# A change to a kernel

A Trainium2 kernel in Tile. Each change is traced through the code before it is run; then its result is given, and at the end why.

## The kernel

This version passes the check below. Parts that the changes do not touch are left out, as marked.

~~~python
import math
from contextlib import ExitStack
import concourse.bass as bass
import concourse.tile as tile
from concourse import bass_isa, mybir
from concourse._compat import with_exitstack
from concourse.masks import make_identity
F32 = mybir.dt.float32
BF16 = mybir.dt.bfloat16
I32 = mybir.dt.int32
AF = mybir.ActivationFunctionType
ALU = mybir.AluOpType
AX = mybir.AxisListType
ET = mybir.EngineType
PSUM = bass.MemoryType.PSUM
DRAM = bass.MemoryType.DRAM
P = 128
N = 3125
D = 256
NB = 25
NP = NB * P
LAST = N - (NB - 1) * P
BB = 5
E = 50000
EP, EC = 125, 400
NC = 391
NS = 416
G = 4
NE = 8
ES = 56
DX = D + 4
# ... lines 32 to 34 left out
LOW = -1e30
QS = NS // 4
RS = 16
NR = 40
# ... lines 39 to 46 left out
def bc(ap, shape):
    idx, full = [], []
    own = list(ap.shape)
    for n in shape:
        if n is None:
            idx.append(slice(None))
            full.append(own.pop(0))
        else:
            idx.append(None)
            full.append(n)
    assert not own
    return ap[tuple(idx)].to_broadcast(full)
class Net:
    def __init__(self, ctx, tc, a, out):
# ... lines 61 to 63 left out
        self.dram = ctx.enter_context(tc.tile_pool(name="dram", bufs=1, space=DRAM))
        self.ident = c.tile([P, P], F32, name="ident")
        make_identity(nc, self.ident)
        self.cols = c.tile([P, P], F32, name="cols")
        nc.gpsimd.iota(self.cols, pattern=[[1, P]], base=0, channel_multiplier=0,
                       allow_small_or_imprecise_dtypes=True)
        self.row = c.tile([P, 1], F32, name="row")
        nc.gpsimd.iota(self.row, pattern=[[0, 1]], base=0, channel_multiplier=1,
                       allow_small_or_imprecise_dtypes=True)
        self.before = c.tile([P, P], F32, name="before")
        nc.vector.tensor_scalar(self.before, self.cols, self.row, None, op0=ALU.is_lt)
        self.earlier = c.tile([P, P], F32, name="earlier")
        nc.vector.tensor_scalar(self.earlier, self.cols, self.row, None, op0=ALU.is_gt)
        self.real = c.tile([P, 1], F32, name="real")
        nc.vector.tensor_scalar(self.real, self.row, float(LAST), None, op0=ALU.is_lt)
        self.low = c.tile([P, NE, NE], F32, name="low")
        nc.gpsimd.iota(self.low, pattern=[[1, NE], [-1, NE]], base=0, channel_multiplier=0,
                       allow_small_or_imprecise_dtypes=True)
        nc.vector.tensor_scalar(self.low, self.low, 0.0, None, op0=ALU.is_gt)
        self.first = c.tile([P, NE], F32, name="first")
        nc.gpsimd.iota(self.first, pattern=[[NP, NE]], base=1, channel_multiplier=0,
                       allow_small_or_imprecise_dtypes=True)
        self.ones = c.tile([P, P], F32, name="ones")
# ... lines 87 to 94 left out
        nc.gpsimd.iota(self.goes, pattern=[[P, NB], [NP, 2]], base=0, channel_multiplier=1,
                       allow_small_or_imprecise_dtypes=True)
# ... lines 97 to 100 left out
    def pool(self, name, bufs, space=None, side=None):
        more = {} if space is None else dict(space=space)
        return self.tc.tile_pool(name=name, bufs=bufs, side=side, reuse_waits="tile", **more)
# ... lines 104 to 113 left out
    def rows(self, pool, name):
        w = self.a[name]
        n = w.shape[-1]
        t = pool.tile([P, n], F32, name=name + "_rows")
        self.nc.sync.dma_start(t, bass.AP(tensor=w.tensor, offset=w.offset, ap=[[0, P], [1, n]]))
        return t
    def edges(self):
        nc, tc, c = self.nc, self.tc, self.ec
        self.src = c.tile([P, NS], I32, name="src")
        self.dl = c.tile([P, NS], F32, name="dl")
        self.ew = c.tile([P, NS], F32, name="ew")
        self.blk = c.tile([1, NS], I32, name="blk")
        self.gathers = c.tile([1, 1], I32, name="gathers")
# ... lines 127 to 136 stand in the diff
            nc.sync.dma_start(dst, self.a["dst"])
            nxt = p.tile([EP, EC], I32, name="nxt")
            flat = self.a["dst"].rearrange("p c -> (p c)")
# ... lines 140 to 142 left out
            srcs = p.tile([EP, EC], I32, name="srcs")
            nc.sync.dma_start(srcs, self.a["src"])
            ws = p.tile([EP, EC], F32, name="ws")
# ... lines 146 to 176 left out
        with self.pool("slot", 1, side="right") as p, self.pool("slot_ps", 1, PSUM) as ps:
            fl = p.tile([1, 2, NC], F32, name="fl")
# ... lines 179 to 225 left out
            for i in range(4):
                nc.gpsimd.indirect_dma_start(out=got[:, i, :], out_offset=None, in_=lv,
                                             in_offset=bass.IndirectOffsetOnAxis(ap=chunk[:, i:i + 1], axis=0))
            rows = p.tile([n, 3, 4, P], F32, name="rows")
# ... lines 230 to 248 left out
            for j, out in enumerate((self.src, self.dl, self.ew)):
                q = ps.tile([P, NS], F32, name="tr", bufs=2)
                for i in range(4):
                    nc.tensor.transpose(q[:, i * n:(i + 1) * n], rows[:, j, i, :], self.ident[:n, :n])
                nc.vector.tensor_copy(out, q)
            q = ps.tile([1, NS], F32, name="bt")
            for i in range(4):
                nc.tensor.matmul(q[:, i * n:(i + 1) * n], b[:, i:i + 1], self.ident[:n, :n], start=True, stop=True)
            nc.vector.tensor_copy(self.blk, q)
            self.runs(rows[:, 1], b)
# ... lines 259 to 265 stand in the diff
            nc.vector.tensor_scalar(after, dl, float(P), None, op0=ALU.is_ge)
            ends = p.tile([n, 2, 4], F32, name="ends")
            v = p.tile([n, 4, P], F32, name="v")
            nc.vector.scalar_tensor_tensor(v, before, 1000.0, dl, op0=ALU.mult, op1=ALU.add)
            nc.vector.tensor_reduce(ends[:, 0], v, axis=AX.X, op=ALU.min)
# ... lines 271 to 276 stand in the diff
            d = p.tile([n, 4, P], F32, name="d")
            nc.vector.memset(d[:, :, 0:1], 1.0)
            nc.vector.tensor_tensor(d[:, :, 1:], dl[:, :, 1:], dl[:, :, :P - 1], ALU.is_gt)
# ... lines 280 to 294 stand in the diff
            fl = p.tile([P, 2, NS], F32, name="fl2")
            for j in range(2):
                q = ps.tile([P, NS], F32, name="fl", bufs=2)
                for i in range(4):
                    nc.tensor.matmul(q[:, i * n:(i + 1) * n], wide[:, j, i, :], self.ident[:n, :n],
                                     start=True, stop=True)
                nc.scalar.copy(fl[:, j, :], q)
            first, last = fl[:NE, 0, :], fl[:NE, 1, :]
            nc.vector.memset(self.links, 1.0)
            nc.vector.tensor_tensor(self.links[:, 1, 1:], first[:, 1:], last[:, :NS - 1], ALU.not_equal)
# ... lines 305 to 335 stand in the diff
                self.pool("so_ps", 1, PSUM) as ps:
            di = p.tile([EP, EC], I32, name="di")
# ... lines 338 to 345 left out
            for b in range(nk):
                oh = p2.tile([EP, EC], F32, name="oh")
                nc.vector.tensor_scalar(oh, key, float(b), None, op0=ALU.is_equal, op1=ALU.add,
                                        accum_out=cnt[:, b:b + 1])
            after = p.tile([P, P], F32, name="after")
# ... lines 351 to 354 left out
            all_ = p.tile([P, nk], F32, name="all")
            nc.vector.tensor_copy(all_, q[:, 0, :])
            zero = p.tile([P, EC], F32, name="zero")
# ... lines 358 to 363 left out
            at = p.tile([EP, EC], F32, name="at")
            nc.vector.memset(at, 0.0)
            for b in range(nk):
                oh = p2.tile([EP, EC], F32, name="oh")
# ... lines 368 to 397 left out
        self.nc.scalar.activation(out, x, AF.Identity, bias=off[:, i:i + 1], scale=rs[:, i:i + 1])
# ... lines 399 to 406 left out
    def tok(self, q, xT, t, w, cols=slice(None), bias=None):
        nc, nk = self.nc, w.shape[1]
        if bias is not None:
            nc.tensor.matmul(q, self.ones3, bias, start=True, stop=False)
        for k in range(nk):
            nc.tensor.matmul(q, xT[:, k, t * P:(t + 1) * P], w[:, k, cols],
                             start=(k == 0 and bias is None), stop=(k == nk - 1))
    def three(self, row, out, left, parts, name):
        nc = self.nc
        for k in range(3):
            v = left if k else row
            nc.vector.tensor_copy(parts[:, k, :], v)
            if k < 2:
                nc.vector.tensor_tensor(left, v, parts[:, k, :], ALU.subtract)
        d = self.dram.tile(list(parts.shape), BF16, name=name)
        nc.sync.dma_start(d, parts)
        nc.sync.dma_start(out, d.rearrange("o k f -> (o k) f"))
        return out
# ... lines 425 to 436 left out
    def feat(self, q, xT, s, n, w, f0, more=()):
# ... lines 438 to 441 left out
    def norm_group(self, p, ps, b, keep_xn=False, each=None, turn=True):
# ... lines 443 to 457 left out
    def norm_x(self, ps=None, **how):
# ... lines 459 to 470 left out
    def one_hot(self, pool, g, cols=None, **more):
        oh = pool.tile([P, G, P], F32, name="oh", **more)
# ... lines 473 to 476 left out
        at = agg.rearrange("p t w -> p (t w)")[:, bass.ds(self.block_of(t, ET.DVE) * w, w)]
# ... lines 478 to 481 left out
    def gather_sum(self, pool, ps, table, w, agg, weighted=False, ahead=7, steps=None, cols=None):
# ... lines 483 to 485 left out
        for g in range(NS // G):
# ... lines 487 to 489 left out
                    m = pool.tile([P, n, w], F32, name="msg", bufs=ahead)
                self.gather(m[:, j % n, :], table, g * G + j)
                msg.append(m[:, j % n, :])
            if weighted and cols is not None:
                for j in range(G):
                    nc.scalar.mul(msg[j], msg[j], self.ew[:, g * G + j:g * G + j + 1])
                oh = self.one_hot(pool, g, cols, bufs=3)
            elif weighted:
                oh = pool.tile([P, G, P], F32, name="oh", bufs=3)
# ... lines 499 to 502 left out
            else:
                oh = self.one_hot(pool, g)
# ... lines 505 to 511 left out
    def sum_group(self, ps, oh, msg, w):
        n = 512 // w or 1
        out = []
        for j in range(G):
            if j % n == 0:
                q = ps.tile([P, 512], F32, name="g", bufs=4)
            r = q[:, (j % n) * w:(j % n + 1) * w]
# ... lines 519 to 525 stand in the diff
        M = nh * H
        lo, hi = ((self.lo_rows, self.hi_rows), (self.lo2_rows, self.hi2_rows))[kk - 1]
        rows = self.dram.tile([H, NS, P], F32, name=f"terms{H}")
        BG, LG = 1, 2
        tab = self.dram.tile([NP, H], F32, name=f"tab{H}")
        nc.sync.dma_start(tab.rearrange("(t p) h -> p t h", p=P), al)
        with self.pool("st", 1) as p, self.pool("st2", 2) as p2, \
# ... lines 533 to 546 left out
            dl = self.dl[:, 3 * QS:]
# ... lines 548 to 550 left out
            own = p.tile([P, 1], I32, name="own")
# ... lines 552 to 555 left out
            mine = p.tile([P, 1], F32, name="mine")
            nc.vector.tensor_copy(mine, own)
            head = p.tile([P, 1], F32, name="head")
# ... lines 559 to 572 left out
            def look_up(g):
                lw, hw = wide(lo, g, P, "lw"), wide(hi, g, M, "hw")
                oh = p2.tile([P, kk, G * P], BF16, name="ohl")
# ... lines 576 to 583 left out
            def select(g, hw, q):
                pr = p2.tile([P, G * P], F32, name="pr")
                picked = nc.vector.scalar_tensor_tensor(pr[:M], hw[:M], mine[:M], q[:M], op0=ALU.is_equal,
                                                        op1=ALU.mult)
                q3 = ps.tile([H, G * P], F32, name="q3")
                nc.tensor.matmul(q3, pick[:M], pr[:M], start=True, stop=True)
                if g % BG == 0:
                    self._out = p2.tile([H, BG * G * P], F32, name="outr")
                nc.scalar.copy(self._out[:, (g % BG) * G * P:(g % BG + 1) * G * P], q3)
                if g % BG == BG - 1:
# ... lines 594 to 600 stand in the diff
                part = ase[:, i * QS:(i + 1) * QS, :]
                if i < 3:
                    nc.sync.dma_start(v, rows[:, i * QS:(i + 1) * QS].rearrange("h t e -> t h e"))
                    nc.vector.tensor_tensor(v, v, bc(pen[:, i], [None, H, None]), ALU.add)
                else:
                    nc.vector.tensor_tensor(part, part, bc(far[:, 0], [None, None, H]), ALU.add)
                for h0 in range(0, H, 4):
                    q = ps.tile([P, 512], F32, name="tr")
                    for h in range(4):
                        if i < 3:
                            nc.tensor.transpose(q[:, h * QS:(h + 1) * QS], v[:, h0 + h, :], self.ident[:QS, :QS])
                        else:
                            nc.tensor.transpose(q[:QS, h * P:(h + 1) * P], part[:, :, h0 + h], self.ident)
                    if i < 3:
                        nc.scalar.copy(part[:, :, h0:h0 + 4], q[:, :4 * QS].rearrange("p (h t) -> p t h", h=4))
                    else:
# ... lines 617 to 625 stand in the diff
            for g in range(ng + 1):
                if g < ng:
# ... lines 628 to 630 left out
                done = g * G
                for i in range(2):
                    if (i + 1) * QS <= done - 3 * G < (i + 1) * QS + G:
                        scan(i)
                if g == (ng - 12 if H > 4 else ng):
                    with tc.issue_after(picked.ins):
# ... lines 637 to 709 stand in the diff
        state = {}
        heads = agg[:, :, :D].rearrange("p t (h c) -> p t h c", h=H)
        with ExitStack() as own:
            steps = side(own)
            msgs = own.enter_context(self.pool("msgs", 5))
            ps = own.enter_context(self.pool("gat_ps", 1, PSUM))
# ... lines 716 to 725 stand in the diff
                for j in range(n):
                    at = self.block_of(t0 + j, ET.Activation) * (6 * H)
                    nc.scalar.copy(rows[:, j, :], dmf[:, bass.ds(at, 6 * H)])
                state["pd", k] = pd, ohT, rows
            def look(k, i):
                pd, ohT, rows = state["pd", k]
                for j in range(i * G, (i + 1) * G):
                    nc.tensor.matmul(pd[:, j].rearrange("p s h k -> p (s h k)"), ohT[:, j, :], rows[:, j, :],
                                     start=True, stop=True)
            def weights(k):
                t0, n = k * Z * G, Z * G
# ... lines 737 to 746 stand in the diff
            def fetch(g):
                msg = msgs.tile([P, G, W], F32, name="msg")
                for j in range(G):
                    self.gather(msg[:, j, :D], htab, g * G + j)
                state["msg", g] = msg
            def scale(g):
                msg = state["msg", g]
# ... lines 754 to 762 stand in the diff
                out = []
                for j in range(G):
                    q = ps.tile([P, 512], F32, name="g", bufs=2)[:, :W]
                    nc.tensor.matmul(q, oh[:, j, :], msg[:, j, :], start=True, stop=True)
# ... lines 767 to 770 left out
            look(0, 1)
            weights(0)
# ... lines 773 to 783 stand in the diff
                    k = g // Z
                    if g % Z == 0:
# ... lines 786 to 796 left out
                    next(steps, None)
                if g < ng and during is not None:
# ... lines 799 to 824 stand in the diff
            for i in range(BB):
                nc.scalar.activation(o[:, i, :], o[:, i, :], AF.Identity, bias=off[:, i:i + 1], scale=rs[:, i:i + 1])
            between()
            nc.vector.tensor_tensor(o, o, bc(gamma, [None, BB, None]), ALU.mult)
            between()
            nc.vector.tensor_tensor(self.x[:, s], self.x[:, s], o, ALU.add)
            between()
# ... lines 832 to 845 left out
        nc.vector.tensor_reduce(m, v, axis=AX.X, op=ALU.add)
# ... lines 847 to 857 left out
    def through(self, pool, ps, wT, bd, w, own=False):
# ... lines 859 to 874 left out
    def key_values(self, mw, mp, ps, w, bias, gb, hc, bd, nb=BB):
# ... lines 876 to 886 left out
        zero = mw.tile([1, D], F32, name="zero")
# ... lines 888 to 929 left out
        nc.vector.tensor_scalar(nbv, bv, float(N), None, op0=ALU.mult)
# ... lines 931 to 945 left out
        mp = own.enter_context(self.pool("mix2", 2))
        mz = own.enter_context(self.pool("mix1", 1))
        ps = own.enter_context(self.pool("mix_ps", 2, PSUM))
        pre = "L0_mix_"
        w = self.weight(mw, pre + "w_qkv")
        bias = self.row_of_three(mw, pre + "b_kv")
# ... lines 952 to 988 left out
        pre = "L1_mix_"
# ... lines 990 to 1030 left out
    def mix2(self, mw, own):
        nc, tc = self.nc, self.tc
        mp = own.enter_context(self.pool("mix2", 2))
        mz = own.enter_context(self.pool("mix1", 1))
        ps = own.enter_context(self.pool("mix_ps", 2, PSUM))
        pre = "L2_mix_"
        w, wo = self.weight(mw, pre + "W_qkv"), self.weight(mw, pre + "W_out")
        bias, bq, bv = self.row_of_three(mw, pre + "b_qkv"), self.plain(mw, pre + "b_q"), self.plain(mw, pre + "b_v")
        fr = mw.tile([P, NB, 2], F32, name="fr")
        def steps():
            self.add_rows(mz, "L2_gnn_beta", pre + "b_out")
            self.centre(mz, w[:, :, :512], D)
            self.centre(mz, bias[0:1, None, :512], D)
            q = ps.tile([P, 512], F32, name="mm")
            for k in range(2):
# ... lines 1046 to 1052 stand in the diff
                self.three(bias[0:1, f:f + n], bias3[:, f:f + n], room()[:, :n], parts, f"qkv_b3_{f}")
            yield
            acc = ps.tile([P, 2, D], F32, name="acc", bufs=1)
            zero = mz.tile([1, 512], F32, name="zero")
            nc.vector.memset(zero, 0.0)
            nc.tensor.matmul(acc.rearrange("p k f -> p (k f)"), self.ones[0:1, :], zero, start=True, stop=False)
            tot = ps.tile([1, D], F32, name="tot", bufs=1)
            for t in range(NB):
                n = LAST if t == NB - 1 else P
                q = ps.tile([P, 512], F32, name="mm")
                self.tok(q, self.xT, t, w, slice(0, 512), bias=bias3[:, :512])
                qk = mp.tile([P, 2, D], F32, name="qk")
                s2 = mp.tile([P, 2], F32, name="s2")
# ... lines 1066 to 1111 left out
            for k in range(2):
# ... lines 1113 to 1115 left out
                nc.scalar.copy(vo[:, k, :], q)
            q = ps.tile([P, 512], F32, name="mm")[0:1, :D]
            for j in range(2):
                nc.tensor.matmul(q, bv[:, j:j + 1], wo[:, j, :], start=(j == 0), stop=(j == 1))
            bo = mz.tile([3, D], F32, name="bo")
            nc.scalar.copy(bo[0:1], q)
            parts = room().bitcast(BF16)[:, :3 * D].rearrange("o (k f) -> o k f", k=3)
# ... lines 1123 to 1129 stand in the diff
                    nc.scalar.activation(q2[:, k, :n], q, AF.Square, bias=bq[:, k:k + 1])
                yield
                for i in range(n // P):
                    t = s // P + i
                    q = ps.tile([P, 512], F32, name="mm")
                    self.tok(q[:, :D], q2, i, ko)
                    self.tok(q[:, D:], self.xT, t, vo, bias=bo3)
# ... lines 1137 to 1141 left out
    def mix3(self, mw, own, ps):
        tc = self.tc
        mp = own.enter_context(self.pool("mix2", 2))
        mz = own.enter_context(self.pool("mix1", 1))
        pre = "L3_mix_"
# ... lines 1147 to 1166 left out
        parts = pool.tile([P, 3, f], BF16, name="sp3")
# ... lines 1168 to 1174 left out
    def mixture(self, whole, mark, pre, names, kind, gate, gate_b, H, act, twice=False, affine=None):
# ... lines 1176 to 1188 left out
        def begin(own, ps=None):
# ... lines 1190 to 1249 left out
            at = r.tile([P, BB, 2], F32, name="at")
            last = r.tile([P, BB], F32, name="last")
            nc.vector.tensor_reduce(last, pos, axis=AX.X, op=ALU.max)
            both = r.tile([P, BB], F32, name="both")
# ... lines 1254 to 1287 left out
                zero = p.tile([P, NE], F32, name="zero")
# ... lines 1289 to 1309 left out
                q = few.tile([P, ES], F32, name="own")
                nc.tensor.matmul(q, self.ones[0:1, :], place, start=True, stop=True)
                own, void = (p.tile([P, ES], F32, name=n) for n in ("own", "void"))
# ... lines 1313 to 1411 left out
        nc.vector.tensor_reduce(m, lg, axis=AX.X, op=ALU.max)
# ... lines 1413 to 1419 left out
        nc.vector.tensor_reduce(s, e, axis=AX.X, op=ALU.add)
        if guard:
            none = pool.tile([P, nb], F32, name="none")
# ... lines 1423 to 1428 left out
        other, own = bc(v, [None, None, n, None]), bc(v, [None, None, None, n])
# ... lines 1430 to 1436 left out
        nc.vector.tensor_reduce(sel, gt, axis=AX.X, op=ALU.add)
# ... lines 1438 to 1451 left out
                zeros = pool.tile([P, DX], F32, name="zeros")
# ... lines 1453 to 1480 left out
        pre = f"L1_gnn_c{i}_"
        w1, w2 = self.weight(pool, pre + "w1"), self.weight(pool, pre + "w2")
        b1, b2 = self.three_of(pool, pre + "b1"), self.plain(pool, pre + "b2")
        g, be = self.plain(pool, pre + "g"), self.plain(pool, pre + "b")
        tab = self.dram.tile([NP, D], F32, name=pre + "tab")
        agg = pool.tile([P, NB, D], F32, name="agg")
# ... lines 1487 to 1533 left out
            self.rooms = c.tile([P, NR, 2 * NB], BF16, name="rooms")
# ... lines 1535 to 1592 left out
        for t0, n in units:
# ... lines 1594 to 1621 left out
        pre = "L2_ffn_"
        p = whole.enter_context(self.pool("kept", 1, side="right"))
        lp = whole.enter_context(self.pool("kept2", 2, side="right"))
        ps = whole.enter_context(self.pool("kept_ps", 4, PSUM))
# ... lines 1626 to 1656 left out
                junk = lp.tile([P, D], F32, name="junk")
# ... lines 1658 to 1679 left out
                base = r.tile([P, 1], I32, name="base")
# ... lines 1681 to 1712 left out
                both = r.tile([P, 2, NB], F32, name="both")
# ... lines 1714 to 1750 left out
        junk = p.tile([P, NS], F32, name="junk")
# ... lines 1752 to 1754 left out
        nc.vector.tensor_scalar(diag, self.ident, col, None, op0=ALU.mult)
# ... lines 1756 to 1766 left out
        zero = p.tile([P, NB], F32, name="zero")
# ... lines 1768 to 1778 left out
        nc.vector.tensor_reduce(blk, le, axis=AX.X, op=ALU.add)
        for of, to in ((start, s), (first[:, :NB], f), (first[:, 1:], e)):
# ... lines 1781 to 1783 left out
        nc.vector.scalar_tensor_tensor(s, s, float(RS), f, op0=ALU.mult, op1=ALU.add)
        nc.vector.tensor_tensor(slots, e, s, ALU.subtract)
        nc.vector.tensor_scalar(s, s, float(NS), None, op0=ALU.min)
# ... lines 1787 to 1794 left out
        W = NR * RS
        n = RB * RS
        M = NB * n
        at, slots = (p.tile(s, t, name=x) for s, t, x in (([1, NR], I32, "at"), ([P, NR], F32, "slots")))
        ident, ones, less = (p.tile([P, P], BF16, name=x) for x in ("identb", "onesb", "lessb"))
# ... lines 1800 to 1876 left out
    def counts(self, p, ps, cols):
# ... lines 1878 to 1890 left out
        for u in range(NR):
            T = p.tile([P, NB, P], BF16, name="T", bufs=2)
# ... lines 1893 to 1935 left out
            def three(v, *to):
                for k, t in enumerate(to):
                    nc.scalar.copy(t, v)
                    if k < 2:
                        nc.vector.tensor_tensor(v, v, t, ALU.subtract)
# ... lines 1941 to 2117 left out
    def layer3(self):
        nc, tc = self.nc, self.tc
        with ExitStack() as whole:
            begin, route, rest = self.mixture(whole, 2, "L3_ffn_", ("W1", "b1", "W2", "b2"), "again", "L3_ffn_Wr",
# ... lines 2122 to 2131 left out
            with cmp.Else():
                self.dense3(begin, route)
            yield
            rest()
    def store(self):
        nc = self.nc
        o = self.out
# ... lines 2139 to 2145 stand in the diff
        self.long, self.short, self.names = long, short, names
    def tile(self, shape, dtype, name, **more):
        long = name in self.names or name.startswith("L")
        return (self.long if long else self.short).tile(shape, dtype, name=name, **more)
@with_exitstack
def tile_gps(ctx: ExitStack, tc: tile.TileContext, a: dict, out: bass.AP):
    net = Net(ctx, tc, a, out)
    net.deg = net.c.tile([P, NB], F32, name="deg")
    with net.pool("edges", 1) as net.ec:
        with net.pool("xT", 1) as net.xp:
            net.xT = net.xp.tile([P, 2, NP], F32, name="xT")
            last = net.layer3()
# ... lines 2158 to 2222 left out
~~~

## The check

Each version is built for the chip and then run in the instruction-level simulator with its race detector on. The run must end, and the outputs must be finite and agree with the reference within bounds. A version can fail by a data race, a semaphore race, a deadlock, NaN or inf, wrong values, a read of memory that it has not written, or a refusal by the build. The simulator fills memory that was never written with NaN and refuses most reads of bytes that still belong to an earlier tile. Tile gives a tile its slot at its first write; tiles of one tag take their slots in the order in which the code first writes them, while other ready work may be reordered; a deadlock over slots is found when the kernel is built.

## Change 1, to the kernel above

~~~diff
--- before.py
+++ after.py
@@ -127,10 +127,10 @@
         self.counted = self.dram.tile([NP, NB * P], BF16, name="counted")
         self.dl_rows, self.lo_rows, self.hi_rows, self.lo2_rows, self.hi2_rows = (
             self.dram.tile([NS, P], BF16, name=n) for n in ("dl_rows", "lo_rows", "hi_rows", "lo2_rows", "hi2_rows"))
-        self.marks = self.rc.tile([QS, 3, 4, P], F32, name="marks")
+        self.marks = self.rc.tile([QS, 2, 4, P], F32, name="marks")
+        self.sides = self.rc.tile([QS, 2, 4, P], BF16, name="sides")
         self.links = self.rc.tile([NE, 2, NS], F32, name="links")
-        self.last = self.rc.tile([P, NB], I32, name="last")
-        self.none = self.rc.tile([P, NB], F32, name="none")
+        self.islast = self.rc.tile([P, NS], BF16, name="islast")
         listed = self.dram.tile([NC * P, 4], F32, name="listed")
         with self.pool("edge", 1, side="right") as p:
             dst = p.tile([EP, EC], I32, name="dst")
@@ -259,7 +259,8 @@
     def runs(self, dl, b):
         nc, tc, n = self.nc, self.tc, QS
         with self.pool("run", 1, side="right") as p, self.pool("run_ps", 1, PSUM) as ps:
-            reset, pen, later = (self.marks[:, i] for i in range(3))
+            reset, pen = (self.marks[:, i] for i in range(2))
+            later, earlier = (self.sides[:, i] for i in range(2))
             before = p.tile([n, 4, P], F32, name="before")
             nc.vector.tensor_scalar(before, dl, 0.0, None, op0=ALU.is_lt)
             after = p.tile([n, 4, P], F32, name="after")
@@ -271,6 +272,8 @@
             nc.vector.tensor_tensor(later, v, bc(ends[:, 0], [None, None, P]), ALU.is_gt)
             nc.vector.scalar_tensor_tensor(v, after, -1000.0, dl, op0=ALU.mult, op1=ALU.add)
             nc.vector.tensor_reduce(ends[:, 1], v, axis=AX.X, op=ALU.max)
+            nc.vector.tensor_tensor(earlier, v, bc(ends[:, 1], [None, None, P]), ALU.is_lt)
+            nc.vector.tensor_scalar(earlier, earlier, LOW, None, op0=ALU.mult)
             nc.vector.tensor_tensor(before, before, after, ALU.add)
             nc.vector.tensor_scalar(pen, before, LOW, None, op0=ALU.mult)
             nc.vector.tensor_scalar(later, later, LOW, None, op0=ALU.mult)
@@ -280,15 +283,8 @@
             nc.vector.tensor_tensor(v, d, before, ALU.is_gt)
             nc.vector.memset(v[:, :, 0:1], 1.0)
             nc.vector.tensor_scalar(reset, v, LOW, None, op0=ALU.mult)
-            g = p.tile([n, 4, P], F32, name="g")
             b128 = p.tile([n, 4], F32, name="b128")
             nc.vector.tensor_scalar(b128, b, float(P), None, op0=ALU.mult)
-            nc.vector.tensor_tensor(g, dl, bc(b128, [None, None, P]), ALU.add)
-            nc.vector.tensor_scalar(before, before, 1.0, -1e6, op0=ALU.min, op1=ALU.mult)
-            nc.vector.tensor_tensor(g, g, before, ALU.add)
-            nc.vector.tensor_scalar(g, g, -1.0, None, op0=ALU.max)
-            table = self.dram.tile([NS, P], F32, name="nodes")
-            nc.sync.dma_start(table.rearrange("(k t) e -> t k e", k=4), g)
             nc.vector.tensor_tensor(ends, ends, bc(b128, [None, 2, None]), ALU.add)
             wide = p.tile([n, 2, 4, P], F32, name="wide")
             nc.vector.tensor_copy(wide, bc(ends, [None, None, None, P]))
@@ -305,31 +301,20 @@
             nc.vector.tensor_tensor(self.links[:, 0, 1:], first[:, 1:], last[:, 1:], ALU.not_equal)
             nc.vector.tensor_tensor(self.links[:, 0, :], self.links[:, 0, :], self.links[:, 1, :], ALU.max)
             nc.vector.tensor_scalar(self.links, self.links, LOW, None, op0=ALU.mult)
-            node = p.tile([P, NB], F32, name="node")
-            nc.gpsimd.iota(node, pattern=[[P, NB]], base=0, channel_multiplier=1, allow_small_or_imprecise_dtypes=True)
-            k = p.tile([P, NB], F32, name="k")
-            for t in range(NB):
-                junk = p.tile([P, NS], F32, name="junk", bufs=2)
-                nc.vector.tensor_scalar(junk, fl[:, 0, :], node[:, t:t + 1], None, op0=ALU.is_le, op1=ALU.add,
-                                        accum_out=k[:, t:t + 1])
-            nc.vector.tensor_scalar(k, k, -1.0, 0.0, op0=ALU.add, op1=ALU.max)
-            ki = p.tile([P, NB], I32, name="ki")
-            nc.vector.tensor_copy(ki, k)
-            at = p.tile([P, NB, P], F32, name="at")
-            for t in range(NB):
-                nc.gpsimd.indirect_dma_start(out=at[:, t, :], out_offset=None, in_=table,
-                                             in_offset=bass.IndirectOffsetOnAxis(ap=ki[:, t:t + 1], axis=0))
-            places = p.tile([P, P], F32, name="places")
-            nc.vector.tensor_scalar(places, self.cols, 1.0, None, op0=ALU.add)
-            for t in range(NB):
-                nc.vector.scalar_tensor_tensor(at[:, t, :], at[:, t, :], node[:, t:t + 1], places,
-                                               op0=ALU.is_equal, op1=ALU.mult)
-            e = p.tile([P, NB], F32, name="e")
-            nc.vector.tensor_reduce(e, at, axis=AX.X, op=ALU.max)
-            nc.vector.tensor_scalar(self.none, e, 0.0, LOW, op0=ALU.is_equal, op1=ALU.mult)
-            nc.vector.tensor_scalar(e, e, -1.0, 0.0, op0=ALU.add, op1=ALU.max)
-            nc.vector.scalar_tensor_tensor(e, k, float(P), e, op0=ALU.mult, op1=ALU.add)
-            nc.vector.tensor_copy(self.last, e)
+            ends_here = p.tile([1, NS], F32, name="ends_here")
+            nc.vector.memset(ends_here[:, NS - 1:], 1.0)
+            nc.vector.tensor_scalar(ends_here[:, :NS - 1], self.links[0:1, 1, 1:], 0.0, None, op0=ALU.is_lt)
+            q = ps.tile([n, 4], F32, name="eh")
+            for i in range(4):
+                nc.tensor.matmul(q[:, i:i + 1], ends_here[:, i * n:(i + 1) * n], self.ones[0:1, 0:1],
+                                 start=True, stop=True)
+            nc.vector.tensor_copy(v[:, :, :P - 1], d[:, :, 1:])
+            nc.vector.tensor_copy(v[:, :, P - 1], q)
+            nc.vector.tensor_tensor(v, v, before, ALU.is_gt)
+            q = ps.tile([P, NS], F32, name="fl", bufs=2)
+            for i in range(4):
+                nc.tensor.transpose(q[:, i * n:(i + 1) * n], v[:, i, :], self.ident[:n, :n])
+            nc.vector.tensor_copy(self.islast, q)
     def sort_by(self, rec, nk, what, to):
         nc, tc = self.nc, self.tc
         with self.pool("so", 1) as p, self.pool("so2", 2) as p2, \
@@ -519,7 +504,7 @@
             self.summed = self.nc.tensor.matmul(r, oh[:, j, :], msg[j], start=True, stop=True)
             out.append(r)
         return out
-    def source_terms(self, pool, al, H, ase, segm):
+    def source_terms(self, pool, al, H, ase, mxe):
         nc, tc = self.nc, self.tc
         kk = 2 if H > 4 else 1
         nh = (NB + kk - 1) // kk
@@ -594,7 +579,13 @@
                     s, n = g // BG * BG * G, (g % BG + 1) * G
                     nc.sync.dma_start(rows[:, s:s + n].rearrange("h t e -> h (t e)"), self._out[:, :n * P])
                 return picked
-            reset, pen, later = (self.marks[:, i] for i in range(3))
+            reset, pen = (self.marks[:, i] for i in range(2))
+            later, earlier = (self.sides[:, i] for i in range(2))
+            behind = self.marks.rearrange("t i j e -> t (i j e)")
+            between = p.tile([H, NS], F32, name="between")
+            nc.vector.memset(between[:, NS - 1:], LOW)
+            nc.vector.tensor_tensor(between[:, :NS - 1], self.links[:H, 0, :NS - 1], self.links[:H, 1, 1:], ALU.add)
+            begs = p.tile([H, NS], F32, name="begs")
             vals, ends = {}, p.tile([H, NS], F32, name="ends")
             def scan(i):
                 v = p.tile([QS, H, P], F32, name=f"v{i}")
@@ -617,9 +608,15 @@
                         nc.scalar.copy(v[:, h0:h0 + 4, :], q[:QS].rearrange("t (h e) -> t h e", h=4))
                 for h in range(H):
                     nc.vector.tensor_tensor_scan(v[:, h, :], reset[:, i], v[:, h, :], LOW, ALU.add, ALU.max)
-                q = ps.tile([H, QS], F32, name="ce", bufs=1)
-                nc.tensor.transpose(q, v[:, :, P - 1], self.ident[:QS, :QS])
-                nc.vector.tensor_copy(ends[:, i * QS:(i + 1) * QS], q)
+                for h in range(H):
+                    at = i * P + 1
+                    nc.vector.tensor_tensor_scan(v[:, h, ::-1], behind[:, at:at + P][:, ::-1], v[:, h, ::-1], LOW,
+                                                 ALU.add, ALU.max)
+                q = ps.tile([H, 2, QS], F32, name="ce", bufs=1)
+                nc.tensor.transpose(q[:, 0], v[:, :, P - 1], self.ident[:QS, :QS])
+                nc.tensor.transpose(q[:, 1], v[:, :, 0], self.ident[:QS, :QS])
+                nc.vector.tensor_copy(ends[:, i * QS:(i + 1) * QS], q[:, 0])
+                nc.vector.tensor_copy(begs[:, i * QS:(i + 1) * QS], q[:, 1])
                 vals[i] = v
             held = {}
             ng = 3 * QS // G
@@ -637,73 +634,73 @@
                         scan(3)
             scan(2)
             nc.vector.tensor_tensor_scan(ends, self.links[:H, 0, :], ends, LOW, ALU.add, ALU.max)
-            over = p.tile([H, NS], F32, name="over")
-            nc.vector.memset(over[:, 0:1], LOW)
-            nc.vector.tensor_tensor(over[:, 1:], ends[:, :NS - 1], self.links[:H, 1, 1:], ALU.add)
-            q = ps.tile([QS, 4, H], F32, name="ov", bufs=1)
+            nc.vector.tensor_tensor_scan(begs[:, ::-1], between[:, ::-1], begs[:, ::-1], LOW, ALU.add, ALU.max)
+            over = p.tile([H, 2, NS], F32, name="over")
+            nc.vector.memset(over[:, 0, 0:1], LOW)
+            nc.vector.memset(over[:, 1, NS - 1:], LOW)
+            nc.vector.tensor_tensor(over[:, 0, 1:], ends[:, :NS - 1], self.links[:H, 1, 1:], ALU.add)
+            nc.vector.tensor_tensor(over[:, 1, :NS - 1], begs[:, 1:], self.links[:H, 1, 1:], ALU.add)
+            q = ps.tile([QS, 4, 2, H], F32, name="ov", bufs=1)
             for i in range(4):
-                nc.tensor.transpose(q[:, i, :], over[:, i * QS:(i + 1) * QS], self.ident[:H, :H])
-            ov = p.tile([QS, 4, H], F32, name="ovs")
+                for j in range(2):
+                    nc.tensor.transpose(q[:, i, j, :], over[:, j, i * QS:(i + 1) * QS], self.ident[:H, :H])
+            ov = p.tile([QS, 4, 2, H], F32, name="ovs")
             nc.vector.tensor_copy(ov, q)
             for i in range(4):
-                r = p.tile([QS, P, H], F32, name="r", bufs=8 // H)
-                for h in range(H):
-                    nc.vector.scalar_tensor_tensor(r[:, :, h], later[:, i], ov[:, i, h:h + 1], vals[i][:, h, :],
-                                                   op0=ALU.add, op1=ALU.max)
-                nc.sync.dma_start(segm[i * QS * P:(i + 1) * QS * P].rearrange("(t e) h -> t (e h)", e=P),
-                                  r.rearrange("t e h -> t (e h)"))
+                v = vals[i]
+                for h0 in range(0, H, 4):
+                    q = ps.tile([P, 512], F32, name="tr")
+                    for h in range(h0, h0 + 4):
+                        for j, mark in enumerate((later, earlier)):
+                            nc.vector.scalar_tensor_tensor(v[:, h, :], mark[:, i], ov[:, i, j, h:h + 1], v[:, h, :],
+                                                           op0=ALU.add, op1=ALU.max)
+                        nc.tensor.transpose(q[:, (h - h0) * QS:(h - h0 + 1) * QS], v[:, h, :], self.ident[:QS, :QS])
+                    nc.scalar.copy(mxe[:, i * QS:(i + 1) * QS, h0:h0 + 4],
+                                   q[:, :4 * QS].rearrange("p (h t) -> p t h", h=4))
     def gat(self, pool, pre, H, tiny, side, deg=None, after=None, during=None):
         nc, tc = self.nc, self.tc
         C = D // H
-        W = D + H + (deg is not None)
+        W = D + 2 * H + 1
         wd = self.a[pre + "W"]
+        htab = self.dram.tile([NP, D], F32, name=pre + "htab")
+        agg = pool.tile([P, NB, W], F32, name="agg")
+        al = pool.tile([P, 2, NB, H], F32, name="al")
+        both = pool.tile([P, NS, 2, H], F32, name="ase")
+        begin = ExitStack()
+        pool, whole = begin.enter_context(self.pool("head", 1)), pool
         w = pool.tile([P, 2, D + 2 * H], F32, name=pre + "W")
         nc.sync.dma_start(w[:, :, :D], wd.rearrange("(k p) f -> p k f", p=P))
         att = [self.rows(pool, pre + "att_src"), self.rows(pool, pre + "att_dst")]
-        bias, gamma = self.rows(pool, pre + "bias"), self.rows(pool, pre + "gamma")
+        bias = pool.tile([1, D + 2 * H], F32, name="bias")
+        nc.vector.memset(bias[:, D:], 0.0)
+        nc.sync.dma_start(bias[:, :D], self.a[pre + "bias"])
         for s in range(2):
             pr = pool.tile([P, 2, D], F32, name="pr", bufs=1)
             nc.vector.tensor_tensor(pr, w[:, :, :D], bc(att[s], [None, 2, None]), ALU.mult)
             nc.vector.tensor_reduce(w[:, :, D + s * H:D + (s + 1) * H], pr.rearrange("p t (h c) -> p t h c", h=H),
                                     axis=AX.X, op=ALU.add)
-        htab = self.dram.tile([NP, D], F32, name=pre + "htab")
-        segm = self.dram.tile([NS * P, H], F32, name=pre + "segm")
-        agg = pool.tile([P, NB, W], F32, name="agg")
-        al = pool.tile([P, 2, NB, H], F32, name="al")
-        ase = pool.tile([P, NS, H], F32, name="ase")
         with self.pool("gat_ps", 3, PSUM) as ps:
             for b in range(0, NB, BB):
                 for t in range(b, b + BB):
                     q = ps.tile([P, 512], F32, name="mm")[:, :D + 2 * H]
-                    self.tok(q, self.xT, t, w)
+                    nc.tensor.matmul(q, self.ones[0:1, :P], bias, start=True, stop=False)
+                    for k in range(2):
+                        nc.tensor.matmul(q, self.xT[:, k, t * P:(t + 1) * P], w[:, k, :], start=False, stop=(k == 1))
                     nc.scalar.copy(agg[:, t, :D], q[:, :D])
                     nc.vector.tensor_copy(al[:, :, t, :], q[:, D:].rearrange("p (s h) -> p s h", s=2))
                 nc.sync.dma_start(htab[b * P:(b + BB) * P].rearrange("(t p) f -> p t f", p=P), agg[:, b:b + BB, :D])
-        self.source_terms(pool, al[:, 0], H, ase, segm)
-        mx = pool.tile([P, NB, H], F32, name="mx")
-        for t in range(NB):
-            nc.gpsimd.indirect_dma_start(out=mx[:, t, :], out_offset=None, in_=segm,
-                                         in_offset=bass.IndirectOffsetOnAxis(ap=self.last[:, t:t + 1], axis=0))
-        nc.vector.tensor_tensor(mx, mx, bc(self.none, [None, None, H]), ALU.add)
-        nc.vector.tensor_tensor(mx, mx, al[:, 0], ALU.max)
+                nc.gpsimd.memset(agg[:, b:b + BB, :], 0.0)
+        begin.close()
+        pool = whole
         dm3 = pool.tile([P, NB, 2, H, 3], BF16, name="dm3")
-        ws = pool.tile([P, NB, H], F32, name="ws")
-        once = ExitStack()
-        op = once.enter_context(self.pool("once", 1))
-        dm = op.tile([P, NB, 2, H], F32, name="dm")
-        nc.vector.tensor_copy(dm[:, :, 0, :], al[:, 1])
-        nc.vector.tensor_tensor(mx, mx, al[:, 1], ALU.add)
-        nc.vector.scalar_tensor_tensor(dm[:, :, 1, :], mx, 0.2, mx, op0=ALU.mult, op1=ALU.max)
-        left = op.tile([P, NB, 2, H], F32, name="left")
-        for i in range(3):
-            v = left if i else dm
-            nc.vector.tensor_copy(dm3[..., i], v)
-            if i < 2:
-                nc.vector.tensor_tensor(left, v, dm3[..., i], ALU.subtract)
-        nc.vector.tensor_tensor(ws, al[:, 0], al[:, 1], ALU.add)
-        nc.vector.scalar_tensor_tensor(ws, ws, 0.2, ws, op0=ALU.mult, op1=ALU.max)
-        nc.vector.tensor_tensor(ws, ws, dm[:, :, 1, :], ALU.subtract)
-        once.close()
+        with self.pool("once", 1) as op:
+            left = op.tile([P, NB, 2, H], F32, name="left")
+            nc.vector.tensor_copy(left, al.rearrange("p s t h -> p t s h"))
+            for i in range(3):
+                nc.vector.tensor_copy(dm3[..., i], left)
+                if i < 2:
+                    nc.vector.tensor_tensor(left, left, dm3[..., i], ALU.subtract)
+        self.source_terms(pool, al[:, 0], H, both[:, :, 0, :], both[:, :, 1, :])
         dmf = dm3.rearrange("p t s h k -> p (t s h k)")
         Z = 2
         ng = NS // G
@@ -716,10 +713,10 @@
             pds = [ps.tile([P, Z * G, 2, H, 3], F32, name=f"pd{i}") for i in range(2)]
             def terms(k):
                 t0, n = k * Z * G, Z * G
-                dr = pool.tile([P, n, P], BF16, name="dr")
+                dr = pool.tile([P, n, P], BF16, name="dr", bufs=1)
                 rows = self.dl_rows[t0:t0 + n]
                 nc.sync.dma_start(dr, bass.AP(tensor=rows.tensor, offset=rows.offset, ap=[[0, P], [P, n], [1, P]]))
-                ohT = pool.tile([P, n, P], BF16, name="ohT")
+                ohT = pool.tile([P, n, P], BF16, name="ohT", bufs=1)
                 nc.vector.tensor_scalar(ohT, dr, self.row, None, op0=ALU.is_equal)
                 pd = pds[k % 2]
                 rows = pool.tile([P, n, 6 * H], BF16, name="stage")
@@ -737,10 +734,13 @@
                 pd4 = state.pop(("pd", k))[0]
                 pd = pool.tile([P, n, 2, H], F32, name="pds")
                 nc.vector.tensor_reduce(pd, pd4, axis=AX.X, op=ALU.add)
+                mine = both[:, t0:t0 + n]
+                nc.vector.tensor_tensor(mine[:, :, 1, :], mine[:, :, 1, :], pd[:, :, 0, :], ALU.max)
+                zs = pool.tile([P, n, 2, H], F32, name="zs")
+                nc.vector.tensor_tensor(zs, mine, bc(pd[:, :, 1, :], [None, None, 2, None]), ALU.add)
+                nc.vector.scalar_tensor_tensor(zs, zs, 0.2, zs, op0=ALU.mult, op1=ALU.max)
                 z = pool.tile([P, n, H], F32, name="z")
-                nc.vector.tensor_tensor(z, ase[:, t0:t0 + n, :], pd[:, :, 0, :], ALU.add)
-                nc.vector.scalar_tensor_tensor(z, z, 0.2, z, op0=ALU.mult, op1=ALU.max)
-                nc.vector.tensor_tensor(z, z, pd[:, :, 1, :], ALU.subtract)
+                nc.vector.tensor_tensor(z, zs[:, :, 0, :], zs[:, :, 1, :], ALU.subtract)
                 al_ = pool.tile([P, n, H], F32, name="alpha")
                 nc.scalar.activation(al_, z, AF.Exp)
                 state["w", k] = al_
@@ -754,9 +754,10 @@
                 al_ = state["w", g // Z][:, (g % Z) * G:(g % Z + 1) * G, :]
                 mh = msg[:, :, :D].rearrange("p j (h c) -> p j h c", h=H)
                 nc.vector.tensor_tensor(mh, mh, bc(al_, [None, None, None, C]), ALU.mult)
-                nc.vector.tensor_copy(msg[:, :, D:D + H], al_)
-                if deg is not None:
-                    nc.vector.memset(msg[:, :, D + H:], 1.0)
+                nc.scalar.copy(msg[:, :, D:D + H], al_)
+                nc.vector.tensor_tensor(msg[:, :, D + H:D + 2 * H], both[:, g * G:(g + 1) * G, 1, :],
+                                        bc(self.islast[:, g * G:(g + 1) * G], [None, None, H]), ALU.mult)
+                nc.vector.memset(msg[:, :, D + 2 * H:], 1.0)
                 state["oh", g] = self.one_hot(pool, g)
             def sums(g):
                 oh, msg = state.pop(("oh", g)), state.pop(("msg", g))
@@ -773,11 +774,6 @@
             terms(1)
             look(1, 0)
             look(1, 1)
-            nc.scalar.activation(ws, ws, AF.Exp)
-            nc.vector.tensor_tensor(heads, heads, bc(ws, [None, None, None, C]), ALU.mult)
-            nc.vector.tensor_copy(agg[:, :, D:D + H], ws)
-            if deg is not None:
-                nc.vector.memset(agg[:, :, D + H:], 0.0)
             for g in range(ng + 1):
                 if g < ng:
                     fetch(g)
@@ -799,26 +795,55 @@
                     during(g)
             for _ in steps:
                 pass
+        room = both.rearrange("p t s h -> p (t s h)")
+        slots = 4 if H > 4 else 2
+        own = room[:, :slots * BB * D].rearrange("p (k t f) -> p k t f", k=slots, f=D)
+        at = slots * BB * D
+        m, part, ws = (room[:, at + i * NB * H:at + (i + 1) * NB * H].rearrange("p (t h) -> p t h", h=H)
+                       for i in range(3))
+        at += 3 * NB * H
+        gamma, none = room[:, at:at + D], room[:, at + D:at + D + NB]
+        g = self.a[pre + "gamma"]
+        nc.sync.dma_start(gamma, bass.AP(tensor=g.tensor, offset=g.offset, ap=[[0, P], [1, D]]))
         if deg is not None:
-            nc.vector.tensor_copy(deg, agg[:, :, D + H])
+            nc.vector.tensor_copy(deg, agg[:, :, D + 2 * H])
+        nc.vector.tensor_scalar(none, agg[:, :, D + 2 * H], 1.0, -1.0, op0=ALU.min, op1=ALU.add)
+        nc.vector.tensor_tensor(m, al[:, 0], bc(none, [None, None, H]), ALU.mult)
+        nc.vector.tensor_tensor(m, agg[:, :, D + H:D + 2 * H], m, ALU.subtract)
+        nc.vector.tensor_tensor(m, m, al[:, 1], ALU.add)
+        nc.vector.scalar_tensor_tensor(m, m, 0.2, m, op0=ALU.mult, op1=ALU.max)
+        nc.vector.tensor_tensor(ws, al[:, 0], al[:, 1], ALU.add)
+        nc.vector.scalar_tensor_tensor(ws, ws, 0.2, ws, op0=ALU.mult, op1=ALU.max)
+        nc.vector.tensor_tensor(ws, ws, m, ALU.subtract)
+        nc.scalar.activation(ws, ws, AF.Exp)
         if tiny:
-            nc.vector.tensor_scalar(ws, agg[:, :, D:D + H], tiny, None, op0=ALU.add)
-            nc.vector.reciprocal(ws, ws)
+            nc.vector.scalar_tensor_tensor(part, agg[:, :, D:D + H], tiny, ws, op0=ALU.add, op1=ALU.add)
         else:
-            nc.vector.reciprocal(ws, agg[:, :, D:D + H])
+            nc.vector.tensor_tensor(part, agg[:, :, D:D + H], ws, ALU.add)
+        nc.vector.reciprocal(part, part)
+        nc.vector.tensor_tensor(ws, ws, part, ALU.mult)
+        self.gat_end(pool, agg, heads, htab, H, own, part, ws, gamma, after)
+    def gat_end(self, pool, agg, heads, htab, H, rooms, part, ws, gamma, after):
+        nc = self.nc
+        C = D // H
         then, between = after() if after is not None else (None, None)
         between = between or (lambda: None)
         for b in range(0, NB, BB):
             s = slice(b, b + BB)
-            if H > 4 or b < 2 * BB:
-                nc.vector.tensor_tensor(heads[:, s], heads[:, s], bc(ws[:, s], [None, None, None, C]), ALU.mult)
-            else:
-                for t in range(b, b + BB):
-                    for h in range(H):
-                        nc.scalar.mul(heads[:, t, h, :], heads[:, t, h, :], ws[:, t, h:h + 1])
+            own = rooms[:, b // BB % rooms.shape[1]]
+            nc.sync.dma_start(own, htab[b * P:(b + BB) * P].rearrange("(t p) f -> p t f", p=P))
+            oh = own.rearrange("p t (h c) -> p t h c", h=H)
+            few = BB if H == 4 else 2
+            for t in range(few):
+                for h in range(H):
+                    nc.scalar.mul(oh[:, t, h, :], oh[:, t, h, :], ws[:, b + t, h:h + 1])
+            if few < BB:
+                nc.vector.tensor_tensor(oh[:, few:], oh[:, few:], bc(ws[:, b + few:b + BB], [None, None, None, C]),
+                                        ALU.mult)
+            nc.vector.tensor_tensor(heads[:, s], heads[:, s], bc(part[:, s], [None, None, None, C]), ALU.mult)
             o = agg[:, s, :D]
             between()
-            nc.vector.tensor_tensor(o, o, bc(bias, [None, BB, None]), ALU.add)
+            nc.vector.tensor_tensor(o, o, own, ALU.add)
             mv, rs = self.stats(pool, lambda i: agg[:, b + i, :D], BB, "gat")
             off = pool.tile([P, BB], F32, name="off")
             nc.vector.scalar_tensor_tensor(off, mv[:, :, 0], -1.0, rs, op0=ALU.mult, op1=ALU.mult)
@@ -1046,7 +1071,7 @@
                 nc.tensor.matmul(q[:, k:k + 1], bias[0:1, k * P:(k + 1) * P], self.ones[0:1, 0:1], start=True, stop=True)
             nc.vector.tensor_copy(bq, q[:, :2])
             def room():
-                return mp.tile([P, 2, 512], F32, name="q2")[0:1].rearrange("o k f -> o (k f)")
+                return mp.tile([P, 2, 512], F32, name="q2", bufs=1)[0:1].rearrange("o k f -> o (k f)")
             bias3 = bias.bitcast(BF16)
             for f, n in ((0, 512), (512, 256)):
                 parts = room().bitcast(BF16)[:, :3 * n].rearrange("o (k f) -> o k f", k=3)
@@ -1123,7 +1148,7 @@
             bo3 = self.three(bo[0:1], bo.bitcast(BF16)[:, :D], room()[:, :D], parts, "out_b3")
             yield
             for s, n in SUPER:
-                q2 = mp.tile([P, 2, 512], F32, name="q2")
+                q2 = mp.tile([P, 2, 512], F32, name="q2", bufs=1)
                 for k in range(2):
                     q = ps.tile([P, 512], F32, name="mm")[:, :n]
                     self.feat(q, self.xT, s, n, w, k * P)
@@ -2139,7 +2164,7 @@
         for b in range(0, NB - 1, 6):
             nc.sync.dma_start(o[b * P:(b + 6) * P].rearrange("(t p) f -> p t f", p=P), self.x[:, b:b + 6, :])
         nc.sync.dma_start(o[(NB - 1) * P:N], self.x[:LAST, NB - 1, :])
-GAT_ONE = ("agg", "al", "mx", "ase", "dm3", "ws", "zeros")
+GAT_ONE = ("agg", "al", "ase", "dm3", "zeros")
 CONV_ONE = ("agg",)
 class Pools:
     def __init__(self, long, short, names):
~~~

### Trace

1. Hunks in order.
- Setup: `marks` goes from three planes to two F32 planes. `sides` (BF16) and `islast` [128,416] BF16 are new. `last` and `none` go.
- `runs`: adds `earlier`, drops the node table, and adds `ends_here`, PSUM tag `eh` and the `islast` transposes.
- `source_terms`: `segm` becomes `mxe`. A backward scan, `begs`, `between` and a two-plane `over` are added.
- `gat`: bias is folded into `htab`, `both` [P,NS,2,H] replaces `ase`, `agg` is zeroed, W becomes D+2H+1, and `dr`/`ohT` get `bufs=1`.
- Message loop: `weights` and `scale` carry the maximum. The tail reuses `both` as `room`, and `gat_end` is split off.
- `mix2`: both `q2` tile calls get `bufs=1`.
- `GAT_ONE` loses `mx` and `ws`.

2. Backward scan bounds. `behind` flattens `marks` to 2*4*128 = 1024 elements. For i=0 the slice is 1..129, for i=1 it is 129..257, and for i=3 it is 385..513. Element 512 is `pen[:,0,0]`, so does it corrupt the result? It is used only at position 127, where the reversed scan starts from LOW. LOW+0 or LOW+LOW, maxed with a value, leaves the value. For i<3 the extra element is the next chunk's first reset, equal to LOW. This suspicion closes on the initial value LOW.

3. Entries outside the block. An `after` entry has `before` = 1 once the two masks are summed, so `d > before` gives no reset there and the forward maximum is carried to position 127. Going backwards, the last real entry receives that same maximum. The first real entry carries a reset, so `before` entries stay near LOW and `begs` is low for such a row. Could a prior row need it? Its block differs, so `links[:,1]` is LOW for that pair and nothing is lost.

4. Chaining of rows. `between[r] = links[0,r] + links[1,r+1]`. It is zero when row r is a single run joined on both sides. If row r is not joined to r-1, the stopped value in `begs[r]` would be used only by `over[1,r-1]` and by the reversed scan through `between[r-1]`, both of which already add LOW. Column 415 is set to LOW in both `between` and `over[1]`; column 0 is LOW in `over[0]`. All columns are written before they are read.

5. `islast`. For positions 0..126, v takes d one place later; position 127 takes `ends_here` through four K=1 matmuls, giving [104,1] columns. Subtracting `before` by `is_gt` excludes foreign entries. A run that continues into the next row has `ends_here` = 0, so one entry per node is marked. Slot i*104+t matches the transposes. `eh` takes one more PSUM bank; the surrounding `slot_ps` total depends on omitted lines and is not formed.

6. Message algebra. `pd[...,0]` is now the node's own source term and `pd[...,1]` the destination term. `mine[:,:,1]` is maxed with the former, then both planes get the latter and the leaky slope, and z is their difference. A foreign entry gives about -2e29 minus a finite number, so Exp gives 0. The column `both[...,1]*islast` is finite times 0 or 1. For a node without edges, `none` = -1 and `m = 0 + al`; otherwise `none` = 0. W for H=8 is 273 columns, or 1092 bytes, inside one 2 KiB bank.

7. `room` size. For H=8: 4*5*256 = 5120, plus 3*200 = 5720, plus 256+25 = 6001, against 416*16 = 6656. For H=4: 2560+300+281 = 3141 against 3328. Both fit. The aliases are slices of one tile, so the tracker sees the overlaps with the last reads of `both`. The bias DMA's source shape is not printed.

8. `mix2` slots. `mp` is `mix2` with 2 buffers, but tag `q2` now has one: `mp.tile([P, 2, 512], F32, name="q2", bufs=1)`. How many `q2` tiles are live at once? First trip, f=0, n=512: `parts = room().bitcast(BF16)...` makes tile A. The call `self.three(bias[0:1, f:f + n], bias3[:, f:f + n], room()[:, :n], parts, ...)` calls `room()` again, making tile B as `left`.

9. Running `three` by hand. With k=0, `tensor_copy(parts[:, 0, :], row)` is A's first write, so A takes the only slot. Then `tensor_tensor(left, v, parts[:, 0, :], ALU.subtract)` is B's first write, so B needs a slot and must wait for A's release. A's release needs all its accessors. One is k=1, `tensor_copy(parts[:, 1, :], left)`, which reads B. Others are k=2's copy and `nc.sync.dma_start(d, parts)`. So B waits on A, and A's remaining writes wait on B.

10. Can reordering or another line open the cycle? The subtract reads `parts[:, 0, :]`, so B cannot be written before A. The k=1 copy truly reads B. No second slot exists under this tag; the pool's 2 is overridden by `bufs=1`. Before the change A and B took the two slots. The second trip (256 columns) and the later call `self.three(bo[0:1], ..., room()[:, :D], parts, "out_b3")` have the same form: A and B are live together again. The `SUPER` loop alone uses one `q2` at a time and would merely serialise.

11. Other places. `dr` and `ohT` with `bufs=1`: terms(k+1) writes them after look(k)'s reads of `ohT`; the opening lines show look(0,1) and weights(0) before terms(1), so the printed order is consistent. `own` in `gat_end` rotates over 4 or 2 slices with tracked reuse.

12. Weighing. The gather-free maximum traces correctly, and the undisclosed PSUM total and bias shape are only possible concerns. The `q2` cycle lies on every schedule of `mix2`, between two tiles of one single-slot tag. The forecast is a slot deadlock found while the kernel is being built.

Verdict before the run: it deadlocks (chance of passing: 3 in 100).

### Result

The version deadlocked.

~~~text
DeadlockException: Deadlock detected!
Tile q2_38682 (needed by I-38684, InstTensorTensor from kernel.py::405) is waiting for a slot of tag 'q2' (without tag= or offset=, a tile's tag is its name) of pool 'mix2' (bufs=1); all of that tag's slots are held by q2_38681.
If the tiles on a line above must be live at the same time, raise bufs= for their tag or give some of them another tag.
  line 2244, in kernel: with _tile.TileContext(nc) as tc:
~~~

## Trying a fix

Steps 8 to 10 of the trace found this: `q2_38682` is `left`, waiting at the `tensor_tensor` of `three` (I-38684), and `q2_38681` is `parts`. A repair must place both in one `q2` tile, at both callers, keeping `bufs=1` and its saved space.

~~~diff
--- before.py
+++ after.py
@@ -1074,7 +1074,8 @@
                 return mp.tile([P, 2, 512], F32, name="q2", bufs=1)[0:1].rearrange("o k f -> o (k f)")
             bias3 = bias.bitcast(BF16)
-            for f, n in ((0, 512), (512, 256)):
-                parts = room().bitcast(BF16)[:, :3 * n].rearrange("o (k f) -> o k f", k=3)
-                self.three(bias[0:1, f:f + n], bias3[:, f:f + n], room()[:, :n], parts, f"qkv_b3_{f}")
+            for f, n in ((0, 256), (256, 256), (512, 256)):
+                shared = room()
+                parts = shared.bitcast(BF16)[:, :3 * n].rearrange("o (k f) -> o k f", k=3)
+                self.three(bias[0:1, f:f + n], bias3[:, f:f + n], shared[:, 2 * n:3 * n], parts, f"qkv_b3_{f}")
             yield
             acc = ps.tile([P, 2, D], F32, name="acc", bufs=1)
@@ -1145,6 +1146,7 @@
             bo = mz.tile([3, D], F32, name="bo")
             nc.scalar.copy(bo[0:1], q)
-            parts = room().bitcast(BF16)[:, :3 * D].rearrange("o (k f) -> o k f", k=3)
-            bo3 = self.three(bo[0:1], bo.bitcast(BF16)[:, :D], room()[:, :D], parts, "out_b3")
+            shared = room()
+            parts = shared.bitcast(BF16)[:, :3 * D].rearrange("o (k f) -> o k f", k=3)
+            bo3 = self.three(bo[0:1], bo.bitcast(BF16)[:, :D], shared[:, 2 * D:3 * D], parts, "out_b3")
             yield
             for s, n in SUPER:
~~~

Each `three` call now uses one `q2` tile. With 256 columns, `parts` fills bytes 0 to 1536 and `left` bytes 2048 to 3072 of 4096, so they stay apart. The three trips write bias bytes 0 to 512, 512 to 1024 and 1024 to 1536, never ahead of an unread source. No SBUF is added. The remaining risk is a fault elsewhere in this large change, such as a wrong value or another slot wait, that the deadlock hid. Chance of passing: 80 in 100.

The patched version passed the check.

The run confirms that one `q2` tile per call ends the slot cycle and that the outputs agree; the patched version was not run on a chip. The patch cures the fault for the check and keeps the change's `bufs=1`. The "must" in the text before the patch is too strict: as the message says, another tag for one of the two tiles would also let both be live. It gives up the two-trip split of the bias: 768 columns now take three trips, so three DMA round trips. Both printed callers in `mix2` are mended; the `bo` hunk was not tested alone.

## Why change 1 failed

Tile gives a tile its slot at its first write and frees it only after its last access. With `bufs=1`, a second tile of the tag therefore waits to be written until the first is finished with, and no access of the first may depend on the second tile's contents. The rule comes from how Tile assigns slots, and the lifetimes come from `three`. Before the change, the two buffers of pool `mix2` gave `parts` and `left` a slot each.

On a chip. The build stops while the instructions are being ordered, so no program exists and nothing reaches a chip.

The trace in hindsight. The forecast was right by the true cause. Steps 8 and 9 decided it, and step 10 found the same form in the later call, which the patch also changes.

Recounted: 6001 of 6656 and 3141 of 3328 elements in `room`, and 1092 bytes for W of 273. Step 5 left the PSUM total open on omitted lines, and step 7 left the bias source shape open. The patched version passes with those lines untouched, so neither stops the build.

To carry over. When a change lowers `bufs` on a tag made by a helper such as `room()`, count every call whose tiles are live together, including two made for one call of another function. If an access of the first tile depends on the second tile's contents, as the `k=1` copy into `parts` reads `left`, one slot deadlocks. An access that merely stands later in the code, with no such dependence, may be ordered ahead of the second tile's first write.
